# A change to a kernel

A Trainium2 kernel in raw Bass. Each change is traced through the code before it is run; then its result is given, and at the end why.

## The inputs

The reference program's inputs, by name, type and shape:

~~~text
L0_attn_x: float32 [2, 1024, 128]
L0_attn_w_qkv: float32 [128, 384]
L0_attn_w_out: float32 [128, 128]
L0_attn_head_scales: float32 [8]
L0_ffn_norm1_w: float32 [128]
L0_ffn_norm2_w: float32 [128]
L0_ffn_Wq: float32 [128, 128]
L0_ffn_Wdkv: float32 [64, 128]
L0_ffn_Wuk: float32 [128, 64]
L0_ffn_Wuv: float32 [128, 64]
L0_ffn_Wo: float32 [128, 128]
L0_ffn_ln_g: float32 [64]
L0_ffn_ln_b: float32 [64]
L0_ffn_gate_w: float32 [4, 128]
L0_ffn_gate_b: float32 [4]
L0_ffn_W1: float32 [4, 512, 128]
L0_ffn_b1: float32 [4, 512]
L0_ffn_W2: float32 [4, 128, 512]
L0_ffn_b2: float32 [4, 128]
~~~

## The kernel

This version passes the check below. Parts that the changes do not touch are left out, as marked.

~~~python
from contextlib import ExitStack
import numpy as np
import concourse.bass as bass
from concourse import mybir
F32 = mybir.dt.float32
BF16 = mybir.dt.bfloat16
ALU = mybir.AluOpType
ACT = mybir.ActivationFunctionType
AX_X = mybir.AxisListType.X
P = 128
B, T, C = 2, 1024, 128
NT = B * T // P
TB = T // P
NB = B * T // 512
HG = 4
VW = 32
E, HID = 4, 512
HC = HID // P
LAT = 64
SLOTS = 3
# ... lines 21 to 28 left out
        self.gb = self.heads // HG
        self.groups = B * self.gb
        self.gw = HG * hd
        self.kprod = len(products) * hd
ATT = [Attention(0, 16, [(0, 0), (0, 1), (1, 0), (1, 1), (0, 2), (2, 0)], 16 ** -0.5),
       Attention(1, 8, [(0, 0), (0, 1), (1, 0), (1, 1), (0, 2), (2, 0), (1, 2), (2, 1)], 8 ** -0.5)]
KMAX = 96
KEXP = KMAX + 3
GROUPS = [(at, g) for at in ATT for g in range(at.groups)]
NF = len(GROUPS)
def exp_steps():
    out = []
    for qb in range(T // 512):
        for j in [*range(4 * qb, 4 * qb + 4), *range(4 * qb)]:
            lo = max(0, (j - 4 * qb) * P)
            out.append((qb, j, lo, 512 - lo, j >= 4 * qb))
    return out
STEPS = exp_steps()
# ... lines 47 to 55 left out
NU = len(UNITS)
# ... lines 57 to 59 left out
def max_units():
    out = []
    for i in range(TB):
# ... lines 63 to 66 left out
    return out
MAXES = max_units()
NX = len(MAXES)
assert NX % 2 == 0 and NS % PSLOTS == 0
LAG = 2
SCB, SCN = 0, 3
# ... lines 73 to 79 stand in the diff
        out.append((-1 + u / (NX + 6), ("max", 0, u)))
    out += [(-0.1, ("combine", 0)), (-0.09, ("turnmax", 0)), (-0.08, ("rows", 0))]
    taken = [NX] + [0] * NF
    later = []
    total = HG * sum(st[3] for st in STEPS) * 2
    for F in range(NF + 1):
        passed = 0
        def add(step, w=0):
            nonlocal passed
            pos = F + passed / total
            out.append((pos, step))
            passed += w
            for e in later:
                e[0] -= 1
            while later and later[0][0] <= 0:
                out.append((pos, later.pop(0)[1]))
            for G in range(F + 1, min(F + 3, NF)):
                lo, hi = MAX_LATE if G == ATT[0].groups else MAX_SPREAD
                while taken[G - 1] == NX and taken[G] < min(NX, int(NX * (F + passed / total - (G - 1) - lo) / (hi - lo))):
                    out.append((pos, ("max", G, taken[G])))
                    taken[G] += 1
                    if taken[G] == NX:
                        out.append((pos, ("combine", G)))
                        for wait, what in ((2, "turnmax"), (2, "rows")):
                            later.append([wait, (what, G)])
                        later.sort(key=lambda e: e[0])
        for s in range(NS if F < NF else LAG):
            if F < NF:
                for v in range(NU):
                    if UNITS[v][0] == s:
                        add(("scores", F, v), UNITS[v][2] * STEPS[s][3])
                if STEPS[s][4]:
                    out.append((out[-1][0], ("mask", F, s)))
            if s >= LAG or F:
                G, r = (F, s - LAG) if s >= LAG else (F - 1, s - LAG + NS)
                add(("pv", G, r), HG * STEPS[r][3])
                if r in END:
                    q = END.index(r)
                    for wait, what in ((1, "evac"), (3, "turn")):
                        later.append([wait, (what, G, q)])
                    later.sort(key=lambda e: e[0])
# ... lines 121 to 127 stand in the diff
    for m in range(M0, M0 + 5):
        if m < M0 + 4:
            out.append(("proj", m, 0))
        if m > M0:
            out.append(("mid", m - 1))
        if m < M0 + 4:
            out.append(("hi", m))
        if m > M0:
            out += [("lo", m - 1), ("store", m - 1)]
        if m < M0 + 4:
            out.append(("r1", m))
# ... lines 139 to 224 stand in the diff
    banks, k = list(range(8)), 0
    for s in SCHEDULE:
        kind = s[0]
        seen[kind] = seen.get(kind, 0) + 1
        assert s not in nth
        nth[s] = seen[kind]
        if kind == "load":
            banks = [SIDEB] if s[1] == 2 else ([SCB, SCB + 1, SIDEB, PVB] if s[1] == 0 else banks)
# ... lines 233 to 238 stand in the diff
            if bank in reader:
                assert reader[bank] in nth, (s, reader[bank])
                freed_by[s] = reader[bank]
# ... lines 242 to 248 stand in the diff
NTH, BANK_OF, FREED_BY, TURN_OF = plan()
STEP_KINDS = sorted({s[0] for s in SCHEDULE})
def nth(*step):
    return NTH[step]
def build(nc, a, out):
    ctx = ExitStack()
    with ctx:
        def sb(name, shape, dt=F32):
            return ctx.enter_context(nc.sbuf_tensor(name, shape, dt))
        def sem(name):
            return ctx.enter_context(nc.semaphore(name))
        ps = ctx.enter_context(nc.psum_tensor("ps", [P, 8, 512], F32))
# ... lines 261 to 275 left out
        wdkv = sb("wdkv", [P, LAT])
# ... lines 277 to 280 left out
        gate_w = sb("gate_w", [P, E])
        gate_b = sb("gate_b", [P, E])
# ... lines 283 to 286 left out
        w2 = sb("w2", [P, E * HC, C])
        b2p = sb("b2p", [3, E * C], BF16)
        ones3 = sb("ones3", [3, P], BF16)
        x0 = sb("x0", [P, NT, C])
        x1 = sb("x1", [P, NT, C])
        xn = sb("xn", [P, NT, C])
        feat = sb("feat", [P, B * T])
        att = sb("att", [P, TB, B * C])
# ... lines 295 to 300 left out
        hid = work[:, :].rearrange("p (s c n) -> p s c n", s=2, c=HC)
        rest = work[:, 0:1024].rearrange("p (s n) -> p s n", s=2)
        rope = work[:, 1024:2560].rearrange("p (s n) -> p s n", s=3)
        lat = work[:, 2560:3072].rearrange("p (t l) -> p t l", l=LAT)
# ... lines 305 to 317 left out
        logit = sb("logit", [P, NT, E])
        lmax = sb("lmax", [P, NT])
        eq = sb("eq", [P, NT, E])
        onehot = sb("onehot", [P, NT, E])
        used = sb("used", [P, 2, NT])
        scr = [[nc.dram_tensor(f"scr{n}{k}", [3, B, C, T], BF16, kind="Internal").ap() for k in "qk"]
               for n in range(2)]
        done = {k: sem("done_" + k) for k in STEP_KINDS if k not in (
            "scores", "max", "store", "load", "rows", "out", "quiet", "weights", "turn", "turnmax",
            "b2_parts", "combine")}
# ... lines 328 to 334 left out
        given, taken = sem("given"), sem("taken")
# ... lines 336 to 341 left out
        block = ctx.enter_context(nc.Block())
        def loaded(F):
            return sum(32 * len(GROUPS[G][0].products) for G in range(F % SLOTS, F + 1, SLOTS))
        def stored_value(M):
            return 16 * (M // PARTS + 1)
        def scores_at(F, v):
            s, _, nh = UNITS[v]
            bank = ps[:, SCB + (F * NU + v) % SCN, 0:nh * STEPS[s][3]]
            return bank.rearrange("p (h n) -> p h n", h=nh)
        def turn_bank(*step):
            return ps[:, MAXB + TURN_OF[step] % MAXN, :]
        def maxes_at(F, u):
            _, _, _, nh, w = MAXES[u]
            return turn_bank("max", F, u)[:, 0:nh * w].rearrange("p (h w) -> p h w", h=nh)
        def by_group(at, b):
            return vall[:, b * T:(b + 1) * T].rearrange("p (g i w) -> p g i w", g=at.gb, i=TB)
# ... lines 358 to 364 stand in the diff
        def _(sp):
            x_view = a["x"].rearrange("b (t p) c -> p (b t) c", p=P)
            for n in range(NB):
                sp.dma_start(x0[:, 4 * n:4 * n + 4, :], x_view[:, 4 * n:4 * n + 4, :]).then_inc(x_in[n], 16)
                if n == 0:
                    sp.dma_start(w_qkv[:, :], a["w_qkv"]).then_inc(wqkv_in, 16)
                    sp.dma_start(hs[:, :], a["hs"]).then_inc(geo_in, 16)
                    sp.dma_start(sign[:, :, :], a["sign"].rearrange("p (h j) -> p h j", j=3)).then_inc(geo_in, 16)
            def weights():
                for dst, src in [(w_out[:, :], "w_out"), (wq2[:, 0, :], "WqT"), (wdkv[:, :], "WdkvT"),
# ... lines 375 to 377 left out
                                 (gate_w[:, :], "gateT"), (gate_b[:, :], "gate_b")]:
                    sp.dma_start(dst, a[src]).then_inc(w_in, 16)
# ... lines 380 to 382 left out
                for dst, src in [(w1[:, :], "W1T"), (w2[:, :, :], "W2T"), (b1[:, :], "b1T")]:
                    sp.dma_start(dst, a[src]).then_inc(moe_in, 16)
            def move_b2():
                sp.wait_ge(b2_split, 3)
                for p in range(3):
                    sp.dma_start(b2p[p:p + 1, :], b2s[:, p, :]).then_inc(b2_moved, 16)
            def store(M):
                n, b, k, i = split_block(M)
                sp.wait_ge(done["lo"], nth("lo", M))
                dst = scr[n][k][:, b, :, i * 512:(i + 1) * 512]
                sp.dma_start(dst.rearrange("a c t -> c a t"), parts[:, M % PARTS, :, :]).then_inc(stored[M % PARTS], 16)
            def load(F):
                at, g = GROUPS[F]
                first = 8 * at.n + 4 * (g // at.gb)
# ... lines 397 to 400 left out
                for k, dst in enumerate((qs, ks)):
                    for j, pair in enumerate(at.products):
                        src = scr[at.n][k][pair[k]].rearrange("b c t -> (b c) t")[g * at.gw:(g + 1) * at.gw, :]
                        sp.dma_start(dst[j * at.hd:(j + 1) * at.hd, F % SLOTS, :, :],
                                     src.rearrange("(h d) t -> d h t", d=at.hd)).then_inc(qk_in[F % SLOTS], 16)
# ... lines 406 to 411 left out
            for kind, *args in SCHEDULE:
# ... lines 413 to 422 left out
                elif kind == "out":
                    b, i = args
                    sp.wait_ge(done["layer_norm"], nth("layer_norm", 2, b, i))
                    sp.dma_start(tiles(o_view, b, i), tiles(xn, b, i)).then_inc(out_done, 16)
            sp.wait_ge(out_done, 16 * NB)
        @block.gpsimd
        def _(pool):
# ... lines 430 to 446 left out
            pool.memset(ones3[:, :], 1.0).then_inc(made, 1)
# ... lines 448 to 453 left out
            def zeros(F):
                pool.wait_ge(scored, (F - SLOTS + 1) * NU)
                pool.wait_ge(*before)
                pool.memset(qs[ATT[1].kprod:KMAX, F % SLOTS, :, :], 0.0).then_inc(done["zeros"], 1)
                pool.wait_ge(done["zeros"], nth("zeros", F))
            def copy_v(F):
                at, g = GROUPS[F]
                b = g // at.gb
                pool.wait_ge(done["v_out"], nth("v_out", at.n, b, 1))
# ... lines 463 to 465 left out
                src = by_group(at, b)[:, g % at.gb, :, :].rearrange("p i (h d) -> p i h d", h=HG)
                pool.tensor_copy(dst, src).then_inc(done["copy_v"], 1)
# ... lines 468 to 472 left out
            for step in SCHEDULE:
# ... lines 474 to 482 left out
                elif kind == "rotated":
                    M, = args
                    pool.wait_ge(done["rotate"], nth("rotate", M, 1))
                    if M > 8:
                        pool.wait_ge(done["r1"], nth("r1", M - 1))
                    pool.tensor_tensor(rope[:, 2, :], rope[:, 0, :], rope[:, 1, :], ALU.add).then_inc(done["rotated"], 1)
                elif kind == "r1" and args[0] >= 8:
                    M, = args
                    pool.wait_ge(done["hi"], nth("hi", M))
                    pool.wait_ge(done["lo"], nth("lo", M - 2))
                    pool.tensor_tensor(rest[:, M % 2, :], rope[:, 2, :], parts[:, M % PARTS, 0, :],
                                       ALU.subtract).then_inc(done["r1"], 1)
                elif kind == "lo":
                    M, = args
                    pool.wait_ge(done["mid"], nth("mid", M))
                    pool.tensor_tensor(parts[:, M % PARTS, 2, :], rest[:, M % 2, :], parts[:, M % PARTS, 1, :],
# ... lines 499 to 505 stand in the diff
                                       ALU.mult).then_inc(done["hat"], 1)
                elif kind == "x12":
                    b, i = args
                    pool.wait_ge(done["hat"], nth("hat", 1, b, i))
                    pool.tensor_tensor(tiles(x0, b, i), tiles(x0, b, i), tiles(x1, b, i), ALU.add).then_inc(done["x12"], 1)
                else:
                    continue
                before[:] = [done[kind], nth(*step)]
        @block.tensor
        def _(pe):
            def wait_bank(*step):
                if step in FREED_BY:
                    reader = FREED_BY[step]
                    pe.wait_ge(done[reader[0]], nth(*reader))
            def maxima(F, u):
                i, c, h0, nh, w = MAXES[u]
                bank = maxes_at(F, u)
                if F == 0 and u == 0:
                    pe.wait_ge(done["r1"], nth("r1", 7))
                    pe.wait_ge(done["v_out"], nth("v_out", 0, 1, 1))
# ... lines 526 to 530 left out
                if TURN_OF["max", F, u] > MAXN:
                    pe.wait_ge(taken, TURN_OF["max", F, u] - MAXN)
                diagonal = 512 * c + w == (i + 1) * P
                if diagonal:
                    pe.matmul(bank[:, :, w - P:w], identb[:, :], cmask[:, 0:nh, :], start=True, stop=False,
                              skip_group_check=True)
                for h in range(nh):
                    last = pe.matmul(bank[:, h, :], qs[0:KMAX, F % SLOTS, h0 + h, i * P:(i + 1) * P],
                                     ks[0:KMAX, F % SLOTS, h0 + h, 512 * c:512 * c + w],
                                     start=not diagonal, stop=True, skip_group_check=True)
                last.then_inc(given, 1)
            def scores(F, v):
                st, h0, nh = UNITS[v]
                qb, j, lo, n, _ = STEPS[st]
# ... lines 545 to 550 left out
                to = scores_at(F, v)
                for h in range(nh):
                    last = pe.matmul(to[:, h, :], ks[0:KEXP, F % SLOTS, h0 + h, j * P:(j + 1) * P],
                                     qs[0:KEXP, F % SLOTS, h0 + h, qb * 512 + lo:qb * 512 + lo + n],
                                     start=True, stop=True)
                last.then_inc(scored, 1)
            def weigh(F, st):
                qb, j, lo, n, diagonal = STEPS[st]
# ... lines 559 to 565 left out
                for h in range(HG):
                    last = pe.matmul(ps[VW * h:VW * (h + 1), PVB, lo:lo + n],
                                     vs[:, F % VSLOTS, j, VW * h:VW * (h + 1)], pr[:, st % PSLOTS, h, 0:n],
                                     start=(j == 4 * qb), stop=(st == END[qb]), skip_group_check=True)
                last.then_inc(done["pv"], 1)
            def turn(F, q):
                pe.wait_ge(done["evac"], nth("evac", F, q))
                pe.wait_ge(taken, TURN_OF["turn", F, q] - MAXN)
                bank = turn_bank("turn", F, q)
                for t in range(4):
                    last = pe.transpose(bank[:, t * P:(t + 1) * P], ot[:, q, t * P:(t + 1) * P], ident[:, :])
                last.then_inc(given, 1)
            def turn_max(F):
                pe.wait_ge(combined, F + 1)
                pe.wait_ge(taken, TURN_OF["turnmax", F] - MAXN)
                pe.transpose(turn_bank("turnmax", F)[0:HG * TB, 0:P], nmax[:, F % SLOTS, :], ident[:, :]).then_inc(given, 1)
            def feed(src, b, i):
                if src == "x":
                    pe.wait_ge(x_in[2 * b + i], 16)
                    tile = [x0[:, TB * b + 4 * i + t, :] for t in range(4)]
# ... lines 586 to 592 stand in the diff
                    tile = [xn[:, TB * b + 4 * i + t, :] for t in range(4)]
                wait_bank("feed", src, b, i)
                bank = side("feed", src, b, i)
                for t in range(4):
                    last = pe.transpose(bank[:, t * P:(t + 1) * P], tile[t], ident[:, :])
                last.then_inc(done["feed"], 1)
            def project(M, half):
                n, b, k, i = split_block(M)
                if n == 0:
                    pe.wait_ge(done["feat"], nth("feat", "x", b, i))
                    if k == 1:
                        pe.wait_ge(wk_made, 1)
                    weight, src = (wk[:, :] if k else w_qkv[:, 0:C]), feat[:, columns(b, i)]
                elif k == 0:
                    pe.wait_ge(done["feat"], nth("feat", "hat0", b, i))
                    pe.wait_ge(done["partners"], 1)
                    weight, src = wq2[:, half, :], feat[:, columns(b, i)]
                else:
                    pe.wait_ge(done["lat_feat"], nth("lat_feat", b, i))
# ... lines 612 to 633 stand in the diff
            for step in SCHEDULE:
                kind, *args = step
                if kind == "max":
                    maxima(*args)
                elif kind == "scores":
                    scores(*args)
                elif kind == "pv":
                    weigh(*args)
                elif kind == "turn":
                    turn(*args)
                elif kind == "turnmax":
                    turn_max(*args)
                elif kind == "feed":
                    feed(*args)
                elif kind == "proj":
                    project(*args)
                elif kind == "v_proj":
                    n, b, i = args
                    if n == 0:
                        pe.wait_ge(done["feat"], nth("feat", "x", b, i))
                        by_tiles(step, feat[:, columns(b, i)], w_qkv[:, 2 * C:3 * C])
                    else:
                        pe.wait_ge(done["lat_feat"], nth("lat_feat", b, i))
                        by_tiles(step, latT[:, i * 512:(i + 1) * 512], wuv[:, :])
                elif kind == "y":
                    n, b, i = args
                    pe.wait_ge(w_in, 16 * 12)
# ... lines 661 to 681 stand in the diff
                    b, i, c = args
                    wait_bank(*step)
                    pe.matmul(side(*step), w1[:, c * P:(c + 1) * P], feat[:, columns(b, i)],
                              start=True, stop=True).then_inc(done["hidden"], 1)
                elif kind == "expert":
                    expert(*args)
                elif kind == "quiet":
                    pe.wait_ge(exped, NF * NU)
                    pe.wait_ge(done["evac"], NF * 2)
                    pe.wait_ge(taken, len(TURN_OF))
        @block.scalar
        def _(act):
            for step in SCHEDULE:
                kind, *args = step
# ... lines 696 to 703 left out
                elif kind == "evac":
                    F, q = args
                    act.wait_ge(done["pv"], nth("pv", F, END[q]))
                    act.copy(ot[:, q, :], ps[:, PVB, :]).then_inc(done["evac"], 1)
                elif kind == "feat":
                    src, b, i = args
                    act.wait_ge(done["feed"], nth("feed", src, b, i))
                    dst, bank = feat[:, columns(b, i)], side("feed", src, b, i)
                    if src[:3] == "hat":
                        act.wait_ge(w_in, 16 * 12)
                        act.activation(dst, bank, ACT.Identity, scale=norm_w[:, int(src[3]):int(src[3]) + 1]).then_inc(done["feat"], 1)
                    else:
                        act.copy(dst, bank).then_inc(done["feat"], 1)
                elif kind == "hi":
                    M, = args
                    if M < 8:
                        act.wait_ge(done["proj"], nth("proj", M, 0))
                    else:
                        act.wait_ge(done["rotated"], nth("rotated", M))
# ... lines 723 to 726 left out
                    act.copy(parts[:, M % PARTS, 0, :], side("proj", M, 0) if M < 8 else rope[:, 2, :]).then_inc(done["hi"], 1)
                elif kind == "mid":
                    M, = args
                    act.wait_ge(done["r1"], nth("r1", M))
                    act.copy(parts[:, M % PARTS, 1, :], rest[:, M % 2, :]).then_inc(done["mid"], 1)
                elif kind == "v_out":
                    n, b, i = args
                    at = ATT[n]
                    act.wait_ge(done["v_proj"], nth("v_proj", n, b, i))
                    if n == 1:
                        F = ATT[0].gb * (b + 1) - 1
                        act.wait_ge(done["copy_v"], nth("copy_v", F))
                    bank = side("v_proj", n, b, i)
# ... lines 740 to 753 stand in the diff
                    if n == 0:
                        act.wait_ge(done["layer_norm"], nth("layer_norm", 0, b, i))
                    else:
                        act.wait_ge(done["residual"], nth("residual", 1, b, i))
# ... lines 758 to 772 stand in the diff
                    act.activation(latT[:, i * 512:(i + 1) * 512], side("lat_turn", b, i)[0:LAT, :], ACT.Identity,
                                   scale=ln_gb[:, 0:1], bias=ln_gb[:, 1:2]).then_inc(done["lat_feat"], 1)
                elif kind == "relu":
# ... lines 776 to 783 stand in the diff
        @block.vector
        def _(dve):
            linked = [0]
            def link(ins):
                linked[0] += 1
                ins.then_inc(dchain, 1)
                dve.wait_ge(dchain, linked[0])
            def combine(F):
                dve.wait_ge(taken, TURN_OF["max", F, NX - 1])
                dve.tensor_reduce(nmax[:, F % SLOTS, :], mparts[:, F % SLOTS, :, :, :].rearrange("p h i c -> p (h i) c"),
                                  AX_X, ALU.max, negate=True).then_inc(combined, 1)
            def split_max(F):
                index = TURN_OF["turnmax", F]
                src, np = turn_bank("turnmax", F)[0:HG * TB, 0:P], nparts[:, F % SLOTS, :, :]
                dve.wait_ge(given, index)
                dve.tensor_copy(np[:, 0, :], src).then_inc(ns_hi, 1)
                dve.wait_ge(ns_hi, F + 1)
                dve.tensor_tensor(nrow[:, 0, :], src, np[:, 0, :], ALU.subtract).then_inc(taken, 1)
                dve.wait_ge(taken, index)
# ... lines 803 to 805 left out
            def normalise(F, q):
                at, g = GROUPS[F]
                src = turn_bank("turn", F, q).rearrange("p (t h v) -> p t h v", t=4, h=HG)
                dve.wait_ge(given, TURN_OF["turn", F, q])
                dve.reciprocal(rc[:, q, :, :], src[:, :, :, 0]).then_inc(rc_done, 1)
                dve.wait_ge(rc_done, 2 * F + q + 1)
                dst = att[:, 4 * q:4 * q + 4, g * at.gw:(g + 1) * at.gw].rearrange("p i (h d) -> p i h d", h=HG)
                w = rc[:, q, :, :].unsqueeze(3).broadcast_to([P, 4, HG, at.hd])
                dve.tensor_tensor(dst, src[:, :, :, 1:1 + at.hd], w, ALU.mult).then_inc(taken, 1)
            def moments(src, tiles):
                for t in tiles:
                    last = dve.bn_stats(stats[:, t, :], src(t))
                link(last)
# ... lines 819 to 826 stand in the diff
                dve.wait_ge(stored[2], stored_value(5))
                dve.tensor_copy(b2s[:, 0, :], b2).then_inc(b2_split, 1)
                dve.wait_ge(b2_split, 1)
                link(dve.tensor_tensor(b2r, b2, b2s[:, 0, :], ALU.subtract))
                dve.tensor_copy(b2s[:, 1, :], b2r).then_inc(b2_split, 1)
                dve.wait_ge(b2_split, 2)
                dve.tensor_tensor(b2s[:, 2, :], b2r, b2s[:, 1, :], ALU.subtract).then_inc(b2_split, 1)
            def partners():
                dve.wait_ge(w_in, 16 * 12)
                half = ATT[1].hd // 2
                for w in (wq2, wuk):
                    own = w[:, 0, :].rearrange("p (h d) -> p h d", d=2 * half)
                    pair = w[:, 1, :].rearrange("p (h d) -> p h d", d=2 * half)
# ... lines 840 to 852 stand in the diff
                    link(dve.tensor_tensor(onehot[:, t, e], eq[:, t, e], before, ALU.is_gt))
                    if e < E - 1:
                        link(dve.tensor_tensor(used[:, (e + 1) % 2, t], before, eq[:, t, e], ALU.max))
                dve.engine_nop().then_inc(done["pick"], 1)
            dve.wait_ge(wqkv_in, 16)
            dve.wait_ge(geo_in, 32)
            first3 = w_qkv[:, C:2 * C].rearrange("p (h d) -> p h d", h=8)[:, :, 0:3]
            link(dve.tensor_copy(wk[:, :], w_qkv[:, C:2 * C]))
            link(dve.tensor_tensor(geo[:, :, :], first3, sign[:, :, :], ALU.mult))
            link(dve.tensor_reduce(geot[:, :], geo[:, :, :], AX_X, ALU.add))
            link(dve.tensor_tensor(geou[:, :], geot[:, :], hs[:, :], ALU.mult))
            link(dve.tensor_scalar(geot[:, :], geou[:, :], 1.0 / (3.0 * ATT[0].scale), None, ALU.mult))
            link(dve.tensor_tensor(geo[:, :, :], sign[:, :, :], geot[:, :].unsqueeze(2).broadcast_to([P, 8, 3]), ALU.mult))
            wk3 = wk[:, :].rearrange("p (h d) -> p h d", h=8)[:, :, 0:3]
            dve.tensor_tensor(wk3, first3, geo[:, :, :], ALU.add).then_inc(wk_made, 1)
            for step in SCHEDULE:
                kind, *args = step
                if kind == "max":
# ... lines 871 to 874 left out
                    dve.wait_ge(given, TURN_OF["max", F, u])
                    dve.tensor_reduce(mparts[:, F % SLOTS, h0:h0 + nh, i, c], maxes_at(F, u),
                                      AX_X, ALU.max).then_inc(taken, 1)
# ... lines 878 to 887 left out
                elif kind == "r1" and args[0] < 8:
                    M, = args
                    dve.wait_ge(done["hi"], nth("hi", M))
                    if M >= 2:
                        dve.wait_ge(done["lo"], nth("lo", M - 2))
                    dve.tensor_tensor(rest[:, M % 2, :], side("proj", M, 0), parts[:, M % PARTS, 0, :],
                                      ALU.subtract).then_inc(done["r1"], 1)
                elif kind == "residual":
                    n, b, i = args
                    x, to = ((x0, xn), (x1, x0))[n]
                    dve.wait_ge(done["y"], nth("y", n, b, i))
                    dve.tensor_tensor(tiles(to, b, i), tiles(x, b, i), side("y", n, b, i).rearrange("p (t c) -> p t c", c=C),
                                      ALU.add).then_inc(done["residual"], 1)
                elif kind == "moments":
                    which, b, i = args
                    if which == 0:
                        dve.wait_ge(done["residual"], nth("residual", 0, b, i))
                    else:
                        dve.wait_ge(done["pick_up"], nth("pick_up", b, i, E - 1))
                    t0 = TB * b + 4 * i
# ... lines 908 to 916 stand in the diff
                    last.then_inc(done["layer_norm"], 1)
                elif kind == "square_sum":
                    n, b, i = args
                    dve.wait_ge(done["square"], nth("square", n, b, i))
                    t0 = TB * b + 4 * i
# ... lines 922 to 939 stand in the diff
                elif kind == "rotate":
                    M, half = args
                    if M == 8 and half == 0:
                        dve.wait_ge(cs_in, 32)
                        dve.wait_ge(b2_split, 3)
                    if M > 8:
                        dve.wait_ge(done["rotated"], nth("rotated", M - 1))
                    dve.wait_ge(done["proj"], nth("proj", M, half))
                    i = split_block(M)[3]
# ... lines 949 to 966 stand in the diff
OUT = ((B, T, C), "float32")
def shape_constants():
    half = ATT[1].hd // 2
    inv = (np.float32(1.0) / np.power(np.float32(10000.0), np.arange(half, dtype=np.float32) / np.float32(half))).astype(np.float32)
    angle = (np.arange(T, dtype=np.float32)[None, :] * inv[:, None]).astype(np.float32)
    angle = np.tile(angle, (C // half, 1))
    signs = np.array([[(i >> 2 & 1) * 2 - 1, (i >> 1 & 1) * 2 - 1, (i & 1) * 2 - 1] for i in range(8)], np.float32)
    return {"cos": np.cos(angle), "sin": np.sin(angle), "sign": np.tile(signs.reshape(1, 24), (P, 1))}
def kernel(L0_attn_x, L0_attn_w_qkv, L0_attn_w_out, L0_attn_head_scales, L0_ffn_norm1_w, L0_ffn_norm2_w,
# ... lines 976 to 979 left out
    given = {
        "x": L0_attn_x, "w_qkv": L0_attn_w_qkv, "w_out": L0_attn_w_out,
        "hs": np.broadcast_to(np.asarray(L0_attn_head_scales)[None, :], (P, 8)),
# ... lines 983 to 1001 left out
~~~

## The check

Each version is built for the chip and then run in the instruction-level simulator with its race detector on. The run must end, and the outputs must be finite and agree with the reference within bounds. A version can fail by a data race, a semaphore race, a deadlock, NaN or inf, wrong values, a read of memory that it has not written, or a refusal by the build. The simulator fills memory that was never written with NaN and refuses most reads of bytes that still belong to an earlier tile.

## Change 1, to the kernel above

~~~diff
--- before.py
+++ after.py
@@ -73,7 +73,7 @@
 SIDEB, PVB = 3, 4
 MAXB, MAXN = 5, 3
 def split_block(M):
-    return M // 8, M // 4 % 2, M // 2 % 2, M % 2
+    return M // 8, M // 4 % 2, M % 2, M // 2 % 2
 def backbone():
     out = []
     for u in range(NX):
@@ -121,7 +121,7 @@
     out += [(NF + 0.5, e[1]) for e in later]
     return out
 MAX_SPREAD = (-0.2, 0.78)
-MAX_LATE = (0.48, 0.88)
+MAX_LATE = (0.36, 0.86)
 def before_first(b):
     out = [("feed", "x", b, 0), ("feat", "x", b, 0), ("feed", "x", b, 1), ("feat", "x", b, 1)]
     M0 = 4 * b
@@ -139,86 +139,64 @@
     for i in range(2):
         out += [("v_proj", 0, b, i), ("v_out", 0, b, i)]
     return out
-def rms(n, b):
-    out = [("square", n, b, 0), ("square", n, b, 1), ("square_sum", n, b, 0), ("square_sum", n, b, 1),
-           ("rms_root", n, b), ("rms_rec", n, b), ("hat", n, b, 0), ("hat", n, b, 1)]
-    for i in range(2):
-        if n:
-            out.append(("x12", b, i))
-        out += [("feed", f"hat{n}", b, i), ("feat", f"hat{n}", b, i)]
-    return out
-def output(n, b):
-    out = []
-    for i in range(2):
-        out += [("feed", f"att{n}", b, i), ("feat", f"att{n}", b, i)]
-    for i in range(2):
-        out += [("y", n, b, i), ("residual", n, b, i)]
-    return out
-def between(b):
-    out = output(0, b) + [("moments", 0, b, 0), ("moments", 0, b, 1), ("root", 0, b), ("layer_norm", 0, b, 0),
-                          ("layer_norm", 0, b, 1)] + rms(0, b)
-    M0 = 8 + 4 * b
-    tail = {}
-    def block(m):
-        rest = tail.pop(m - 1, [])
-        own = [("proj", m, 0), ("rotate", m, 0), ("proj", m, 1), ("rotate", m, 1), ("rotated", m)]
-        tail[m] = [("hi", m), ("r1", m), ("mid", m), ("lo", m), ("store", m)]
-        mixed = []
-        for k in range(5):
-            mixed.append(own[k])
-            mixed += rest[k:k + 1]
-        return mixed
-    out += [("latent", b), ("lat_copy", b)]
-    q0 = block(M0)
-    out += q0[:2] + [("lat_moments", b)] + q0[2:4] + [("root", 1, b)] + q0[4:]
-    q1 = block(M0 + 1)
-    out += q1[:3] + [("lat_norm", b)] + q1[3:]
-    for i in range(2):
-        out += [("lat_turn", b, i), ("lat_feat", b, i)]
-    out += block(M0 + 2) + block(M0 + 3)
-    v = []
-    for i in range(2):
-        v += [("v_proj", 1, b, i), ("v_out", 1, b, i)]
-    last = tail.pop(M0 + 3)
-    for k in range(5):
-        out += [last[k]] + v[k:k + 1]
-    return out
-def after_second(b):
-    out = output(1, b) + rms(1, b) + [("gate", b), ("pick", b)]
-    NCH = E * HC
-    for c in range(2 * NCH + 2):
-        if c < 2 * NCH:
-            out += [("hidden", b, c // NCH, c % NCH), ("relu", b, c // NCH, c % NCH)]
+def rms(n, b, i):
+    out = [("square", n, b, i), ("square_sum", n, b, i), ("rms_root", n, b, i), ("rms_rec", n, b, i), ("hat", n, b, i)]
+    if n:
+        out.append(("x12", b, i))
+    return out + [("feed", f"hat{n}", b, i), ("feat", f"hat{n}", b, i)]
+def output(n, b, i):
+    return [("feed", f"att{n}", b, i), ("feat", f"att{n}", b, i), ("y", n, b, i), ("residual", n, b, i)]
+def between(b, i):
+    M = 8 + 4 * b + 2 * i
+    return output(0, b, i) + [("moments", 0, b, i), ("root", 0, b, i), ("layer_norm", 0, b, i)] + rms(0, b, i) + [
+        ("latent", b, i), ("lat_copy", b, i), ("proj", M, 0), ("lat_moments", b, i), ("rotate", M, 0),
+        ("proj", M, 1), ("root", 1, b, i), ("rotate", M, 1), ("lat_norm", b, i), ("rotated", M), ("lat_turn", b, i),
+        ("hi", M), ("lat_feat", b, i), ("proj", M + 1, 0), ("r1", M), ("rotate", M + 1, 0), ("mid", M),
+        ("proj", M + 1, 1), ("lo", M), ("store", M), ("rotate", M + 1, 1), ("rotated", M + 1),
+        ("v_proj", 1, b, i), ("hi", M + 1), ("r1", M + 1), ("v_out", 1, b, i), ("mid", M + 1), ("lo", M + 1),
+        ("store", M + 1)]
+def after_second(b, i):
+    out = output(1, b, i) + rms(1, b, i) + [("gate", b, i), ("pick", b, i)]
+    for c in range(E * HC + 2):
+        if c < E * HC:
+            out += [("hidden", b, i, c), ("relu", b, i, c)]
         if c % HC == 1 and c > HC:
             e = c // HC - 1
-            out += [("expert", b, e // E, e % E), ("pick_up", b, e // E, e % E)]
-            if e == E - 1:
-                out.append(("moments", 2, b, 0))
-    out.append(("moments", 2, b, 1))
-    out += [("root", 2, b)]
-    for i in range(2):
-        out += [("layer_norm", 2, b, i), ("out", b, i)]
+            out += [("expert", b, i, e, t) for t in range(4)] + [("pick_up", b, i, e)]
+    return out + [("moments", 2, b, i), ("root", 2, b, i), ("layer_norm", 2, b, i), ("out", b, i)]
+LENGTH = {"feed": 1.0, "feat": 0.7, "y": 1.0, "residual": 0.8, "moments": 1.2, "root": 2.0, "layer_norm": 1.2,
+          "square": 0.6, "square_sum": 0.6, "rms_root": 1.5, "rms_rec": 0.2, "hat": 1.3, "x12": 0.2, "latent": 0.9,
+          "lat_copy": 0.4, "lat_moments": 1.0, "lat_norm": 1.0, "lat_turn": 0.9, "lat_feat": 0.7, "proj": 1.0,
+          "rotate": 0.7, "rotated": 1.2, "hi": 0.6, "r1": 0.8, "mid": 0.6, "lo": 0.8, "store": 0.1, "v_proj": 0.9,
+          "v_out": 0.7, "gate": 0.9, "pick": 1.5, "hidden": 0.9, "relu": 0.7, "expert": 0.9, "pick_up": 1.2, "out": 0.1}
+def spread(steps, first, last):
+    total, passed, out = sum(LENGTH[s[0]] for s in steps), 0, []
+    for s in steps:
+        out.append((first + (last - first) * passed / total, s))
+        passed += LENGTH[s[0]]
     return out
-def spread(steps, first, last):
-    return [(first + (last - first) * k / len(steps), s) for k, s in enumerate(steps)]
 def schedule():
-    late = 3.42
     out = backbone()
     out += spread(before_first(0), -3, -2) + [(-2, ("load", 0)), (-2, ("load", 1))]
     out += spread(before_first(1), -1.99, -1.01) + [(-1.0, ("copy_v", 0))]
     out += [(0.02, ("load", 2)), (0.05, ("weights",)), (0.1, ("partners",)), (0.6, ("b2_parts",)), (1.02, ("load", 3))]
     out += [(-1.005 + 0.7 * F, ("pads", F)) for F in range(SLOTS)]
-    out += spread(between(0), 2.3, late) + [(late, ("load", 4)), (late, ("load", 5))]
-    out += spread(between(1), 4.3, 5.95)
+    out += spread(between(0, 0), *BETWEEN[0]) + spread(between(0, 1), *BETWEEN[1])
+    out += [(BETWEEN[1][1] + 0.001, ("load", 4)), (BETWEEN[1][1] + 0.002, ("load", 5))]
+    out += spread(between(1, 0), *BETWEEN[2]) + spread(between(1, 1), *BETWEEN[3])
     out += [(F - 2 + 0.02, ("load", F)) for F in range(6, NF)]
     out += [(F - 1 + 0.4, ("copy_v", F)) for F in range(1, NF)]
     out += [(F - 2 + 0.1, ("zeros", F)) for F in range(ATT[0].groups, ATT[0].groups + SLOTS)]
-    out += spread(after_second(0), 8.3, 11.98)
-    out += [(12.9, ("quiet",))] + spread(after_second(1), 13, 14)
+    for n in range(3):
+        out += spread(after_second(n // 2, n % 2), *AFTER[n])
+    out += [(12.9, ("quiet",))] + spread(after_second(1, 1), 13, 14)
     return [s for _, s in sorted(out, key=lambda e: e[0])]
+BETWEEN = [(1.5, 2.3), (2.31, 3.3), (3.5, 4.6), (4.61, 5.95)]
+AFTER = [(7.5, 9.3), (9.31, 11.3), (11.5, 12.85)]
 SCHEDULE = schedule()
 READER = {"feed": "feat", "y": "residual", "latent": "lat_copy", "lat_turn": "lat_feat", "v_proj": "v_out",
           "gate": "pick", "hidden": "relu", "expert": "pick_up"}
+assert all(k in LENGTH for k in READER)
 def plan():
     nth, bank_of, freed_by, turn_of = {}, {}, {}, {}
     seen, reader = {}, {}
@@ -233,6 +211,9 @@
         elif kind == "quiet":
             banks = list(range(8))
         if kind in READER or kind == "proj":
+            if kind == "expert" and s[4]:
+                bank_of[s] = bank_of[s[:4] + (0,)]
+                continue
             bank = banks[k % len(banks)]
             k += 1
             bank_of[s] = bank
@@ -242,7 +223,7 @@
             if kind == "proj":
                 reader[bank] = ("r1", s[1]) if s[1] < 8 else ("rotate", s[1], s[2])
             else:
-                reader[bank] = (READER[kind],) + s[1:]
+                reader[bank] = (READER[kind],) + s[1:4]
         if kind in ("max", "turn", "turnmax"):
             turn_of[s] = len(turn_of) + 1
     return nth, bank_of, freed_by, turn_of
@@ -358,7 +339,9 @@
         def side(*step):
             return ps[:, BANK_OF[step], :]
         def tiles(t, b, i):
-            return t[:, TB * b + 4 * i:TB * b + 4 * i + 4, :]
+            return t[:, block_tiles(b, i), :]
+        def block_tiles(b, i):
+            return slice(TB * b + 4 * i, TB * b + 4 * i + 4)
         def columns(b, i):
             return slice(b * T + i * 512, b * T + i * 512 + 512)
         @block.sync
@@ -499,7 +482,7 @@
                                        ALU.subtract).then_inc(done["lo"], 1)
                 elif kind == "hat":
                     n, b, i = args
-                    pool.wait_ge(done["rms_rec"], nth("rms_rec", n, b))
+                    pool.wait_ge(done["rms_rec"], nth("rms_rec", n, b, i))
                     t0 = TB * b + 4 * i
                     pool.tensor_tensor(tiles(xn, b, i), tiles((x1, x0)[n], b, i),
                                        rstd[:, 4, t0:t0 + 4].unsqueeze(2).broadcast_to([P, 4, C]),
@@ -586,7 +569,7 @@
                 elif src[:3] == "att":
                     at = ATT[int(src[3])]
                     F = GROUPS.index((at, at.gb * (b + 1) - 1))
-                    pe.wait_ge(taken, TURN_OF["turn", F, 1])
+                    pe.wait_ge(taken, TURN_OF["turn", F, i])
                     tile = [att[:, 4 * i + t, b * C:(b + 1) * C] for t in range(4)]
                 else:
                     pe.wait_ge(done["hat"], nth("hat", int(src[3]), b, i))
@@ -612,22 +595,20 @@
                     weight, src = wuk[:, half, :], latT[:, i * 512:(i + 1) * 512]
                 wait_bank("proj", M, half)
                 pe.matmul(side("proj", M, half), weight, src, start=True, stop=True).then_inc(done["proj"], 1)
-            def by_tiles(step, src, weight, width=C, tiles=4):
+            def by_tiles(step, src, weight, width=C):
                 wait_bank(*step)
-                for t in range(tiles):
+                for t in range(4):
                     last = pe.matmul(side(*step)[:, t * width:(t + 1) * width], src[:, t * P:(t + 1) * P], weight,
                                      start=True, stop=True)
                 last.then_inc(done[step[0]], 1)
-            def expert(b, i, e):
-                bank = side("expert", b, i, e)
-                wait_bank("expert", b, i, e)
+            def expert(b, i, e, t):
+                to = side("expert", b, i, e, t)[:, t * P:(t + 1) * P]
+                wait_bank("expert", b, i, e, t)
                 pe.wait_ge(done["relu"], nth("relu", b, i, e * HC + HC - 1))
-                for t in range(4):
-                    pe.matmul(bank[:, t * P:(t + 1) * P], ones3[0:3, :], b2p[0:3, e * C:(e + 1) * C],
-                              start=True, stop=False, skip_group_check=True)
-                    for c in range(HC):
-                        last = pe.matmul(bank[:, t * P:(t + 1) * P], hid[:, e % 2, c, t * P:(t + 1) * P],
-                                         w2[:, e * HC + c, :], start=False, stop=(c == HC - 1), skip_group_check=True)
+                pe.matmul(to, ones3[0:3, :], b2p[0:3, e * C:(e + 1) * C], start=True, stop=False, skip_group_check=True)
+                for c in range(HC):
+                    last = pe.matmul(to, hid[:, e % 2, c, t * P:(t + 1) * P], w2[:, e * HC + c, :],
+                                     start=False, stop=(c == HC - 1), skip_group_check=True)
                 last.then_inc(done["expert"], 1)
             pe.wait_ge(made, 3)
             pe.wait_ge(wqkv_in, 16)
@@ -661,21 +642,21 @@
                     pe.wait_ge(done["feat"], nth("feat", f"att{n}", b, i))
                     by_tiles(step, feat[:, columns(b, i)], (w_out, wo)[n][:, :])
                 elif kind == "latent":
-                    b, = args
-                    pe.wait_ge(done["feat"], nth("feat", "hat0", b, 1))
-                    by_tiles(step, feat[:, b * T:(b + 1) * T], wdkv[:, :], LAT, TB)
+                    b, i = args
+                    pe.wait_ge(done["feat"], nth("feat", "hat0", b, i))
+                    by_tiles(step, feat[:, columns(b, i)], wdkv[:, :], LAT)
                 elif kind == "lat_turn":
                     b, i = args
-                    pe.wait_ge(done["lat_norm"], nth("lat_norm", b))
+                    pe.wait_ge(done["lat_norm"], nth("lat_norm", b, i))
                     wait_bank(*step)
                     for t in range(4):
                         last = pe.transpose(side(*step)[0:LAT, t * P:(t + 1) * P], lat[:, 4 * i + t, :], ident[:, :])
                     last.then_inc(done["lat_turn"], 1)
                 elif kind == "gate":
-                    b, = args
-                    pe.wait_ge(done["feat"], nth("feat", "hat1", b, 1))
-                    by_tiles(step, feat[:, b * T:(b + 1) * T], gate_w[:, :], E, TB)
-                    if b == 0:
+                    b, i = args
+                    pe.wait_ge(done["feat"], nth("feat", "hat1", b, i))
+                    by_tiles(step, feat[:, columns(b, i)], gate_w[:, :], E)
+                    if (b, i) == (0, 0):
                         pe.wait_ge(moe_in, 16 * 3)
                         pe.wait_ge(b2_moved, 16 * 3)
                 elif kind == "hidden":
@@ -740,14 +721,14 @@
                     act.copy(by_group(at, b)[:, :, 4 * i:4 * i + 4, :],
                              bank.rearrange("p (i g w) -> p g i w", i=4, g=at.gb)).then_inc(done["v_out"], 1)
                 elif kind == "root":
-                    which, b = args
+                    which, b, i = args
                     if which == 1:
-                        act.wait_ge(done["lat_moments"], nth("lat_moments", b))
+                        act.wait_ge(done["lat_moments"], nth("lat_moments", b, i))
                     else:
-                        act.wait_ge(done["moments"], nth("moments", which, b, 1))
+                        act.wait_ge(done["moments"], nth("moments", which, b, i))
                     if which == 0:
                         act.wait_ge(made, 9)
-                    t = slice(TB * b, TB * (b + 1))
+                    t = block_tiles(b, i)
                     act.activation(rstd[:, 0, t], mv[:, t, 1], ACT.Sqrt, bias=eps5[:, 0:1]).then_inc(done["root"], 1)
                 elif kind == "square":
                     n, b, i = args
@@ -758,15 +739,16 @@
                     act.activation(feat[:, columns(b, i)].rearrange("p (t c) -> p t c", c=C),
                                    tiles((x1, x0)[n], b, i), ACT.Square).then_inc(done["square"], 1)
                 elif kind == "rms_root":
-                    n, b = args
-                    act.wait_ge(done["square_sum"], nth("square_sum", n, b, 1))
-                    t = slice(TB * b, TB * (b + 1))
+                    n, b, i = args
+                    act.wait_ge(done["square_sum"], nth("square_sum", n, b, i))
+                    t = block_tiles(b, i)
                     act.activation(rstd[:, 2, t], rstd[:, 3, t], ACT.Sqrt, bias=eps6[:, 0:1],
                                    scale=1.0 / C).then_inc(done["rms_root"], 1)
                 elif kind == "lat_copy":
-                    b, = args
-                    act.wait_ge(done["latent"], nth("latent", b))
-                    act.copy(lat[:, :, :], side("latent", b).rearrange("p (t l) -> p t l", l=LAT)).then_inc(done["lat_copy"], 1)
+                    b, i = args
+                    act.wait_ge(done["latent"], nth("latent", b, i))
+                    act.copy(lat[:, 4 * i:4 * i + 4, :],
+                             side("latent", b, i)[:, 0:4 * LAT].rearrange("p (t l) -> p t l", l=LAT)).then_inc(done["lat_copy"], 1)
                 elif kind == "lat_feat":
                     b, i = args
                     act.wait_ge(done["lat_turn"], nth("lat_turn", b, i))
@@ -776,8 +758,8 @@
                     b, i, c = args
                     if (b, i, c) == (0, 0, 0):
                         act.wait_ge(done["lo"], nth("lo", 15))
-                    if c % HC == 0 and nth("expert", b, i, c // HC) > 2:
-                        act.wait_ge(done["expert"], nth("expert", b, i, c // HC) - 2)
+                    if c % HC == 0 and nth("expert", b, i, c // HC, 3) > 8:
+                        act.wait_ge(done["expert"], nth("expert", b, i, c // HC, 3) - 8)
                     act.wait_ge(done["hidden"], nth("hidden", b, i, c))
                     act.activation(hid[:, c // HC % 2, c % HC, :], side("hidden", b, i, c), ACT.Relu,
                                    bias=b1[:, c:c + 1]).then_inc(done["relu"], 1)
@@ -819,8 +801,8 @@
                 for t in tiles:
                     last = dve.bn_aggr(mv[:, t, :], stats[:, t, :])
                 return last
-            def invert(to, root, b):
-                t = slice(TB * b, TB * (b + 1))
+            def invert(to, root, b, i):
+                t = block_tiles(b, i)
                 return dve.reciprocal(rstd[:, to, t], rstd[:, root, t])
             def b2_parts():
                 dve.wait_ge(b2_in, 16)
@@ -840,13 +822,13 @@
                     link(dve.tensor_scalar(pair[:, :, 0:half], own[:, :, half:2 * half], -1.0, None, ALU.mult))
                     link(dve.tensor_copy(pair[:, :, half:2 * half], own[:, :, 0:half]))
                 dve.engine_nop().then_inc(done["partners"], 1)
-            def pick(b):
-                t = slice(TB * b, TB * (b + 1))
-                gates = side("gate", b)[:, 0:TB * E].rearrange("p (t e) -> p t e", e=E)
-                dve.wait_ge(done["gate"], nth("gate", b))
-                link(dve.tensor_tensor(logit[:, t, :], gates, gate_b[:, :].unsqueeze(1).broadcast_to([P, TB, E]), ALU.add))
+            def pick(b, i):
+                t = block_tiles(b, i)
+                gates = side("gate", b, i)[:, 0:4 * E].rearrange("p (t e) -> p t e", e=E)
+                dve.wait_ge(done["gate"], nth("gate", b, i))
+                link(dve.tensor_tensor(logit[:, t, :], gates, gate_b[:, :].unsqueeze(1).broadcast_to([P, 4, E]), ALU.add))
                 link(dve.tensor_reduce(lmax[:, t], logit[:, t, :], AX_X, ALU.max))
-                link(dve.tensor_tensor(eq[:, t, :], logit[:, t, :], lmax[:, t].unsqueeze(2).broadcast_to([P, TB, E]), ALU.is_equal))
+                link(dve.tensor_tensor(eq[:, t, :], logit[:, t, :], lmax[:, t].unsqueeze(2).broadcast_to([P, 4, E]), ALU.is_equal))
                 link(dve.tensor_copy(onehot[:, t, 0], eq[:, t, 0]))
                 for e in range(1, E):
                     before = eq[:, t, 0] if e == 1 else used[:, e % 2, t]
@@ -908,9 +890,8 @@
                     moments(lambda t: xn[:, t, :], range(t0, t0 + 4)).then_inc(done["moments"], 1)
                 elif kind == "layer_norm":
                     which, b, i = args
-                    if i == 0:
-                        dve.wait_ge(done["root"], nth("root", which, b))
-                        link(invert(1, 0, b))
+                    dve.wait_ge(done["root"], nth("root", which, b, i))
+                    link(invert(1, 0, b, i))
                     for t in range(TB * b + 4 * i, TB * b + 4 * i + 4):
                         last = dve.tensor_scalar((xn if which else x1)[:, t, :], xn[:, t, :], mv[:, t, 0:1],
                                                  rstd[:, 1, t:t + 1], ALU.subtract, ALU.mult)
@@ -922,18 +903,19 @@
                     dve.tensor_reduce(rstd[:, 3, t0:t0 + 4], feat[:, columns(b, i)].rearrange("p (t c) -> p t c", c=C),
                                       AX_X, ALU.add).then_inc(done["square_sum"], 1)
                 elif kind == "rms_rec":
-                    n, b = args
-                    dve.wait_ge(done["rms_root"], nth("rms_root", n, b))
-                    invert(4, 2, b).then_inc(done["rms_rec"], 1)
+                    n, b, i = args
+                    dve.wait_ge(done["rms_root"], nth("rms_root", n, b, i))
+                    invert(4, 2, b, i).then_inc(done["rms_rec"], 1)
                 elif kind == "lat_moments":
-                    b, = args
-                    dve.wait_ge(done["lat_copy"], nth("lat_copy", b))
-                    moments(lambda t: lat[:, t - TB * b, :], range(TB * b, TB * (b + 1))).then_inc(done["lat_moments"], 1)
+                    b, i = args
+                    dve.wait_ge(done["lat_copy"], nth("lat_copy", b, i))
+                    t0 = TB * b + 4 * i
+                    moments(lambda t: lat[:, t - TB * b, :], range(t0, t0 + 4)).then_inc(done["lat_moments"], 1)
                 elif kind == "lat_norm":
-                    b, = args
-                    dve.wait_ge(done["root"], nth("root", 1, b))
-                    link(invert(1, 0, b))
-                    for t in range(TB):
+                    b, i = args
+                    dve.wait_ge(done["root"], nth("root", 1, b, i))
+                    link(invert(1, 0, b, i))
+                    for t in range(4 * i, 4 * i + 4):
                         last = dve.tensor_scalar(lat[:, t, :], lat[:, t, :], mv[:, TB * b + t, 0:1],
                                                  rstd[:, 1, TB * b + t:TB * b + t + 1], ALU.subtract, ALU.mult)
                     last.then_inc(done["lat_norm"], 1)
@@ -949,18 +931,18 @@
                     dve.tensor_tensor(rope[:, half, :], side("proj", M, half), (cos, sin)[half][:, i * 512:(i + 1) * 512],
                                       ALU.mult).then_inc(done["rotate"], 1)
                 elif kind == "pick":
-                    if args[0] == 0:
+                    if args == [0, 0]:
                         dve.wait_ge(w_in, 16 * 12)
                     pick(*args)
                 elif kind == "pick_up":
                     b, i, e = args
-                    dve.wait_ge(done["expert"], nth("expert", b, i, e))
+                    dve.wait_ge(done["expert"], nth("expert", b, i, e, 3))
                     if e == 0:
                         dve.wait_ge(done["x12"], nth("x12", b, i))
                     else:
                         dve.wait_ge(done["pick_up"], nth("pick_up", b, i, e - 1))
                     for t in range(TB * b + 4 * i, TB * b + 4 * i + 4):
-                        last = dve.scalar_tensor_tensor(out=xn[:, t, :], in0=side("expert", b, i, e)[:, (t % 4) * C:(t % 4 + 1) * C],
+                        last = dve.scalar_tensor_tensor(out=xn[:, t, :], in0=side("expert", b, i, e, 0)[:, (t % 4) * C:(t % 4 + 1) * C],
                                                         scalar=onehot[:, t, e:e + 1], in1=(xn if e else x0)[:, t, :],
                                                         op0=ALU.mult, op1=ALU.add)
                     last.then_inc(done["pick_up"], 1)
~~~

### Trace

1. Hunks in order.
- `split_block`: k and i swap bits.
- `MAX_LATE` moves to (0.36, 0.86).
- Step lists are cut per (b, i). `spread` is weighted by `LENGTH`. `BETWEEN` and `AFTER` give positions.
- `plan`: `expert` gains t, t>0 shares t=0's bank, and the reader key becomes `s[1:4]`.
- `block_tiles` is added, and `hat` waits per i.
- `feed` of att waits for turn (F, i). `by_tiles` always runs 4 tiles.
- `expert` does one 128-column slice per call.
- `latent`, `gate`, `lat_*`, `root`, `rms_*`, `invert` and `pick` work on 4 tiles.
- `relu` and `pick_up` use expert counts for t=3.

2. Does the block numbering stay consistent? M=8 gives (1,0,0,0), M=9 (1,0,1,0), M=10 (1,0,0,1), M=15 (1,1,1,1). `between(b, i)` uses M = 8+4b+2i for q and M+1 for k, both with that i. Layer 0's M=1 is k=1, i=0, and both x feats precede it. `store`, `project` and `rotate` all take i from `split_block`. Each batch still owns the same four M values. The waits inside `load` are left out, but its printed `first` still names that set.

3. Can `feed att` precede the turn it waits for? That would deadlock PE. Step widths are 512,384,256,128 and then 512,384,256,128,512×4, sum 4608, so the denominator is 9216 per head. `pv` of step 3 is added at s=5. `turn` needs three more adds. With two score units in s=6, the third is pv(4), at (2432+1280)/9216 = 0.403. Even one add later it is 0.458. So turn(1,0) is near 1.40 and the feed is at 1.5. turn(3,0) is at 3.40 against 3.5, turn(7,0) at 7.40 against 7.5, and turn(11,0) at 11.40 against 11.5.

4. For q=1, pv(11) comes at s=1 of the next F and turn at about (1152+1024)/9216 = 0.236. So turn(1,1) is 2.24 against 2.31, turn(3,1) 4.24 against 4.61, turn(7,1) 8.24 against 9.31. turn(11,1) lands by 12.5, before 13. Every such wait points backwards in `SCHEDULE`.

5. Does `TURN_OF["turn", F, i]` cover the bytes read? The feed reads att tiles 4i..4i+3, and `normalise(F, q)` writes tiles 4q..4q+3. Earlier groups' turns have smaller indices, and DVE raises `taken` in that order. F=7, q=1 may still write tiles 4..7 while tiles 0..3 are read, which is disjoint. Layer 1's first write, from turn(4,0), follows layer 0's b=0 feeds on PE. MATMULs complete in program order by the Trainium skill's TensorE page, so the write after read is ordered.

6. Maxima and loads. G=4 maxima start at 3+0.36; load 4 is at 3.301, and zeros(4) at 2.1. G=5 starts no earlier than 3.8, with load 5 at 3.302 and zeros(5) at 3.1. Blocks 8..11 are stored before 3.3. The last of 12..15 comes before 5.95, and load 8 is at 6.02. copy_v(4), at 3.4, follows v_out(1,0,1). v_out(1,0,0), before 2.3, waits copy_v(1) at 0.4; v_out(1,1,0) waits copy_v(3) at 2.4. All go backwards.

7. Side banks. From load 2 until quiet only bank 3 serves. The reader order in `between` is lat_copy before proj(M,0), rotate(M,0) before proj(M,1), rotate(M,1) before lat_turn, lat_feat before proj(M+1,0), rotate(M+1,0) before proj(M+1,1), rotate(M+1,1) before v_proj, and v_out before the next feed. The assertion on `reader[bank] in nth` holds. `s[1:4]` keeps all arguments of feed and v_proj, and drops only t from expert.

8. Expert. c runs 0..17; experts come at c=5, 9, 13, 17. t=0 waits for the bank, and t=1..3 take the same bank with `k` unchanged. Could the split break accumulation? Each call opens with `start=True`, adds four matmuls on its own 128 columns, and ends before the next t. The Trainium skill's PSUM page says the flag clears bits of the bank, not data, so finished slices keep their values. Backbone matmuls between calls go to banks 0..2 and 4..7. `pick_up` waits for t=3, so DVE does not read the bank while PE writes it. `hidden` cannot take the bank earlier, as it waits for `pick_up`.

9. `hid` reuse: expert number k ends at count 4k. The relu wait is 4k−8 when 4k>8. For k=3 that is 4, the end of expert 1 on the same `e % 2` slot; for k=16 it is 56, the end of expert 14. For k=1 nothing is needed beyond `lo` 15. Is old `lat` data still being read from `work`? The relu waits for `hidden`, which PE issues after every lat_turn.

10. `rope` and `rest`: rotate(M+1,0) waits rotated(M), and rotated(M+1) waits r1(M), which itself waits hi(M). All are listed earlier. r1(M) waits lo(M−2), which has read that `rest` slot. Pool order is rotated, r1, lo per M, consistent with those waits. M=8 still waits for `b2_split` 3; `b2_parts` is at 0.6, ahead of 1.5. The guard lines in `hi` are left out and unchanged.

11. `lat`, `latT`, `feat`: lat_copy(b,i) writes 4i..4i+3, and lat_moments, lat_norm and lat_turn use exactly those. lat_feat(1,0) rewrites latT columns 0..511 after lat_turn(1,0), which is behind v_proj(1,0,0) on PE. Square overwrites feat only after residual has waited for y. The hat feat follows square_sum through rms_rec, hat and feed. Latent and gate now read only columns(b,i), and wait for that feat.

12. Statistics: `mv`, `stats` and `rstd` are indexed by t. root(1,b,i) overwrites rstd row 0 after the layer_norm chain has passed through square, hat and latent. lat_moments rewrites mv behind the same chain. `invert` is linked before its scalar use on both paths; the Trainium skill warns that the DRAIN alone would not make that read safe. hat waits rms_rec for its own i.

13. Shapes and first waits: latent uses 256 columns and gate 16, with matching views. `args == [0, 0]` compares lists, because `kind, *args` makes a list. gate(0,0) is the first gate, and its moe and b2 waits precede hidden, so ACT's use of b1 follows by `hidden`. x12 reads x0 after hat, and pick_up(e=0) waits x12. `LENGTH` holds every kind passed to `spread`.

14. Weighing: no fault is found. The riskiest new access is the early `feed("att0", 0, 0)` at 1.5 while group 1 is still running. It is closed by `pe.wait_ge(taken, TURN_OF["turn", F, i])` with turn(1,0) at about 1.40. The split expert bank is closed by the t=3 wait. Remaining doubt lies in the omitted lines; the forecast is a pass.

Verdict before the run: it passes the check (chance of passing: 83 in 100).

### Result

The version deadlocked.

~~~text
DeadlockException: Deadlock detected!
simulate(): machine quiescent with 22 timeline(s) still parked — deadlock:
  core 0 I-1398: parked on SemWait { wait: SyncWait { sync_type: semaphore, id: 160, ant_name: Some("taken"), wait_mode: sem_ge_imm, wait_value: Some(108), wait_reg: None }, receive_overhead_ns: 12 }
  core 0 I-171: parked on SemWait { wait: SyncWait { sync_type: semaphore, id: 164, ant_name: Some("np_ready"), wait_mode: sem_ge_imm, wait_value: Some(3), wait_reg: None }, receive_overhead_ns: 0 }
  core 0 I-490: parked on SemWait { wait: SyncWait { sync_type: semaphore, id: 158, ant_name: Some("exped"), wait_mode: sem_ge_imm, wait_value: Some(60), wait_reg: None }, receive_overhead_ns: 35 }
  core 0 I-5267: parked on SemWait { wait: SyncWait { sync_type: semaphore, id: 104, ant_name: Some("done_feed"), wait_mode: sem_ge_imm, wait_value: Some(5), wait_reg: None }, receive_overhead_ns: 8 }
  core 0 I-6833: parked on SemWait { wait: SyncWait { sync_type: semaphore, id: 159, ant_name: Some("given"), wait_mode: sem_ge_imm, wait_value: Some(108), wait_reg: None }, receive_overhead_ns: 7 }
[cut]
~~~

## Trying a fix

The printed waits fit one cycle: the tensor engine needs `taken` 108 at `feed("att0", 0, 0)`, the vector engine needs `given` 108, and the scalar engine needs `done_feed` 5. The message is cut. With likely END steps 3 and 11, `backbone` puts pv 10 and 11 of the previous group into s=0 and s=1 of every F above 0. That adds 1024 per head, so turn(F, 0) stands at F + (2432 + 1280 + 1024)/9216 = F.514, not F.403. `turn("turn", 1, 0)` therefore has index 80 + 27 + 1 = 108 and follows the feed at 1.5 from `BETWEEN`. A repair must place the i=0 feeds behind that turn. The starts 3.5, 7.5 and 11.5 carry the same slip. Moving the four starts keeps the exact data wait.

~~~diff
--- before.py
+++ after.py
@@ -192,6 +192,6 @@
     out += [(12.9, ("quiet",))] + spread(after_second(1, 1), 13, 14)
     return [s for _, s in sorted(out, key=lambda e: e[0])]
-BETWEEN = [(1.5, 2.3), (2.31, 3.3), (3.5, 4.6), (4.61, 5.95)]
-AFTER = [(7.5, 9.3), (9.31, 11.3), (11.5, 12.85)]
+BETWEEN = [(1.53, 2.3), (2.31, 3.3), (3.53, 4.6), (4.61, 5.95)]
+AFTER = [(7.53, 9.3), (9.31, 11.3), (11.53, 12.85)]
 SCHEDULE = schedule()
 READER = {"feed": "feat", "y": "residual", "latent": "lat_copy", "lat_turn": "lat_feat", "v_proj": "v_out",
~~~

Each first-half feed now follows its turn at F.514, while second-half turns near 2.236, 4.236 and 8.236 already precede their feeds, and turn(11, 1) comes before 13. The ends of the spans stay, so loads and `copy_v` keep their places relative to them. No buffer or count changes. The remaining risk is a fault in the per-half chains or in left-out guards that the early deadlock hid; the recounted index 108 makes the cause itself firm. Chance of passing: 86 in 100.

The patched version passed the check.

The pass confirms that placing the four first-half feeds behind their turns closes the order; it was not run on a chip, and no start was tested alone. The patch cures the fault and gives up 0.03 of schedule position before each start. Index 108 also rests on a guess, 38 maxima per group from the partly left-out `max_units`, and the positions of the turns rest on `END` and `UNITS`, whose lines are left out. The scalar engine's wait for `done_feed` 5 is not part of the cycle: that engine is held up behind it, and the cycle runs between the tensor and the vector engine. `turn("turn", 1, 0)` should read `("turn", 1, 0)`. No further place needs mending in the printed lines.

## Why change 1 failed

The deciding rule comes from the code: each engine walks `SCHEDULE` in order, so a wait that needs, directly or through another engine, work that stands later in the engine's own list can never be met. Here the feed waits for `taken` 108, which the vector engine raises only after `given` 108, and the tensor engine raises that in turn(1, 0), behind the feed. A chip would hang too; the Trainium skill's hang page names unsatisfiable waits as a cause. Before the change `between(0)` started at 2.3, after turn(1, 1) at 2.236, and that protected the feeds.

The trace in hindsight. Step 3 went wrong: "the third is pv(4), at (2432+1280)/9216 = 0.403". It assumed that only group F's own `pv` steps had been added by then, and missed what `G, r = (F, s - LAG) if s >= LAG else (F - 1, s - LAG + NS)` carries over from the group before.

Step 4 counted this carry-over for q=1 (its 0.236 recounts correctly), so the two steps used different sums. "Even one add later it is 0.458" has the same omission.

The other values in step 3 (3.40, 7.40, 11.40) are wrong alike and should be 3.514, 7.514 and 11.514. So step 4's "Every such wait points backwards" and step 14's "no fault is found" and "turn(1,0) at about 1.40" are false. The wait that step 14 says closes the early feed is the one that could never be met. The trace named no second fault, and the patched version showed none.

To carry over. When a change moves a step that waits, directly or through another engine, on another step of the same engine's ordered list, compute both positions with everything the generator adds, including work carried over from the previous group. Margins of a few hundredths need the exact sum.
